# A change to a kernel

A Trainium2 kernel in raw Bass. Each change is traced through the code before it is run; then its result is given, and at the end why.

## The inputs

From the reference program:

~~~python
kernel_name = 'mk_seq_postln_d1_jaxref_r4_0c6e3d'
_drawn_inputs = setup_inputs
def setup_inputs(seed: int=0):
    np.random.seed(seed)
    _w = jnp.asarray
    def _L0_attn_setup():
        import jax, jax.numpy as jnp
        import numpy as np
        import math
        DIM = 256
        HEADS = 16
        HEAD_DIM = DIM // HEADS
        B, N = (1, 1024)
        key = jax.random.key(seed)
        k1, k2, k3, k4 = jax.random.split(key, 4)
        content = jax.random.normal(k1, (B, N, DIM), dtype=jnp.float32)
        Wq = jnp.eye(DIM, dtype=jnp.float32) + 0.02 * jax.random.normal(k2, (DIM, DIM), dtype=jnp.float32)
        Wk = jnp.eye(DIM, dtype=jnp.float32) + 0.02 * jax.random.normal(k3, (DIM, DIM), dtype=jnp.float32)
        Wv = jnp.eye(DIM, dtype=jnp.float32) + 0.02 * jax.random.normal(k4, (DIM, DIM), dtype=jnp.float32)
        return {'content': content, 'Wq': Wq, 'Wk': Wk, 'Wv': Wv}
    _L0_attn_in = _L0_attn_setup()
    def _L0_ffn_setup():
        import jax, jax.numpy as jnp
        import numpy as np
        import math
        DMODEL = 256
        DFF = 1024
        NUM_EXPERTS = 8
        TOPK = 2
        CAP_FACTOR = 1.25
        EPS = 1.1920929e-07
        def _trunc_normal(key, shape, fan_in, scale=1.0):
            std = scale * (1.0 / fan_in) ** 0.5
            return jax.random.truncated_normal(key, -2.0, 2.0, shape, jnp.float32) * std
        key = jax.random.key(seed)
        ks = jax.random.split(key, 5)
        return {'x': jax.random.normal(ks[0], (2, 512, DMODEL), jnp.float32), 'router_weight': _trunc_normal(ks[1], (NUM_EXPERTS, DMODEL), DMODEL), 'ff_pre_act_weight': _trunc_normal(ks[2], (NUM_EXPERTS, DFF, DMODEL), DMODEL), 'gate_weight': _trunc_normal(ks[3], (NUM_EXPERTS, DFF, DMODEL), DMODEL), 'ff_post_act_weight': _trunc_normal(ks[4], (NUM_EXPERTS, DMODEL, DFF), DFF)}
    _L0_ffn_in = _L0_ffn_setup()
    _d = {'L0_attn_content': _L0_attn_in['content'], 'L0_attn_Wq': _L0_attn_in['Wq'], 'L0_attn_Wk': _L0_attn_in['Wk'], 'L0_attn_Wv': _L0_attn_in['Wv'], 'L0_ffn_router_weight': _L0_ffn_in['router_weight'], 'L0_ffn_ff_pre_act_weight': _L0_ffn_in['ff_pre_act_weight'], 'L0_ffn_gate_weight': _L0_ffn_in['gate_weight'], 'L0_ffn_ff_post_act_weight': _L0_ffn_in['ff_post_act_weight']}
    _x0 = _d['L0_attn_content']
    _d['L0_attn_content'] = jax.random.normal(jax.random.fold_in(jax.random.key(seed), 1), (2, 2048, 256), dtype=_x0.dtype)
    del _x0
    return _d
def setup_inputs(seed=0):
    import zlib
    import numpy as np
    out = dict(_drawn_inputs(seed))
    spreads = {}
    factors = {}
    for name, (base, spread) in spreads.items():
        noise = np.random.default_rng([zlib.crc32(name.encode()), seed]).standard_normal(out[name].shape)
        drawn = base * np.exp(spread * noise) if base else spread * noise
        out[name] = jnp.asarray(drawn.astype(out[name].dtype))
    for name, factor in factors.items():
        out[name] = (out[name] * factor).astype(out[name].dtype)
    return out
~~~

## The kernel

This version passes the check below. Parts that the changes do not touch are left out, as marked.

~~~python
import concourse.bass as bass
from concourse import mybir
from contextlib import ExitStack
FP32 = mybir.dt.float32
BF16 = mybir.dt.bfloat16
FP32R = mybir.dt.float32r
I32 = mybir.dt.int32
U32 = mybir.dt.uint32
ALU = mybir.AluOpType
ACT = mybir.ActivationFunctionType
AX = mybir.AxisListType
P = 128
B, N, D = 2, 2048, 256
H, HD = 16, 16
T = B * N
NH = B * H
DC = D // P
TT = T // P
NT = N // P
BLK = 512
E, TOPK, F = 8, 2, 1024
FC = F // P
CAP = 1280
CT = CAP // P
GA = 512
GC = CAP - 2 * GA
NA, NC = GA // P, GC // P
NSLOT = E * CT
# ... lines 29 to 34 left out
NG = N // BLK
# ... lines 36 to 62 left out
GH = 4
NGP = NH // GH
GPB = H // GH
# ... lines 66 to 77 left out
SLOTS = score_slots()
NS = len(SLOTS)
# ... lines 80 to 101 left out
TURN_AT = (14, 35, 57, 93)
# ... lines 103 to 113 left out
    opened, last = set(), {}
# ... lines 115 to 137 left out
LW = 32
# ... lines 139 to 171 left out
        last = nc.vector.tensor_tensor(rstd, rstd, tmp, ALU.mult)
# ... lines 173 to 175 left out
def program(nc, x_tok, x_T, wq, wk, wv, wr_T, w1_T, wg_T, w2_T, out):
    ctx = ExitStack()
    with ctx:
        def sem(name):
            return ctx.enter_context(nc.semaphore(name))
        def sb(stack, name, shape, dt=FP32):
            return stack.enter_context(nc.sbuf_tensor(name, shape, dt))
        def ps(stack, name, shape, dt=FP32):
            return stack.enter_context(nc.psum_tensor(name, shape, dt))
# ... lines 185 to 189 left out
        ident = sb(ctx, "ident", [P, P])
        ones = sb(ctx, "ones", [P, P])
        before = sb(ctx, "before", [P, P])
        after = sb(ctx, "after", [P, 4, P])
        one_head = sb(ctx, "one_head", [P, DC, H], BF16)
        flag = sb(ctx, "flag", [1, 4], I32)
# ... lines 196 to 269 left out
        with ExitStack() as st, nc.Block() as block:
# ... lines 271 to 318 left out
            def _(sp):
# ... lines 320 to 337 left out
                for n in range(NB):
# ... lines 339 to 353 left out
                    b, cols = n // NG, slice(n % NG * BLK, (n % NG + 1) * BLK)
                    for i in range(2):
                        sp.wait_ge(proj_split, U + U * n + DC * (i + 1))
                        for s in range(3):
                            sp.dma_start(split_dram[i, s, b * D:(b + 1) * D, cols].rearrange("(c p) t -> p c t", p=P),
                                         parts[:, s, DC * i:DC * (i + 1), cols]).then_inc(parts_stored[n % NG], 16)
                    sp.wait_ge(v_read, 4 + 4 * (n + 1))
                    at = n % NG * 4 * VW
                    sp.dma_start(v_dram[b * GPB:(b + 1) * GPB, :, at:at + 4 * VW].rearrange("g p c -> p g c"),
                                 vst[:, n % NG].rearrange("p g t c -> p g (t c)")).then_inc(parts_stored[n % NG], 16)
# ... lines 364 to 367 left out
            def _(pe):
# ... lines 369 to 405 left out
                nc.tensor.matmul(proj[0:1, 0, 0:H], top[:], ident[0:H, 0:H], start=True, stop=True).then_inc(top_row, 1)
            @block.scalar
            def _(act):
                act.sem_inc(v_read, 4)
                def split_w(m):
                    act.wait_ge(w_loaded[m], 16)
                    nc.scalar.activation(w[0][:, m], w_in[:, m], ACT.Copy).then_inc(w_hi, 1)
                def split_x(n):
                    act.wait_ge(xT_loaded[n % XR], n // XR * 16 + 16)
                    for c in range(DC):
                        nc.scalar.activation(x[0][:, n % 2, c, :], xT[:, n % XR, c, :], ACT.Copy).then_inc(x_hi, 1)
                def one_block(b, i, j):
# ... lines 418 to 422 left out
                    cols = bass.ds(i * (2 * BLK) + j * BLK, BLK)
                    for u in range(U + 1):
                        at = i * (2 * U) + (b * (U * NB // B) + j * U + u)
                        if u < U:
                            act.wait_ge(proj_ready, at + 1)
                            nc.scalar.activation(sq[:, u, :], proj[:, u, :], ACT.Square).then_inc(sq_ready, 1)
                            nc.scalar.activation(parts[:, 0, u, cols], proj[:, u, :], ACT.Copy).then_inc(hi_ready, 1)
                        if u >= 1:
                            act.wait_ge(proj_read, at + U)
                            nc.scalar.activation(parts[:, 1, u - 1, cols], rest[:, (u - 1) % 2, :], ACT.Copy).then_inc(mid_ready, 1)
                    if (b, i, j) == (0, 0, 0):
                        act.wait_ge(none_ready, 4)
                    for t in range(4):
                        act.wait_ge(v_ready, i * 8 + (b * (4 * NB // B) + 4 * j + 2 * (t // 2) + 2))
                        nc.scalar.activation(vst[:, bass.ds(i * 2 + j, 1), :, t, :].rearrange("p o g (h c) -> p (o g) h c", c=HD + 1)[:, :, :, 0:HD],
                                             vps[:, t // 2, t % 2, :].rearrange("p (g h d) -> p g h d", g=GPB, h=GH),
                                             ACT.Copy).then_inc(v_read, 1)
# ... lines 440 to 447 left out
                nc.scalar.activation(shift[:, 1, 0:N - BLK], qn[:, 0:N - BLK], ACT.Identity, bias=k8[:], scale=0.125).then_inc(shift_ready, 1)
            @block.vector
            def _(dve):
# ... lines 451 to 460 left out
                def one_block(b, i, j):
# ... lines 462 to 474 left out
                    nc.vector.tensor_reduce(qm[:, bass.ds(i * 2 + j, 1)], norm[0:H, 0, :], AX.X, ALU.max).then_inc(norm_read, 1)
                    nc.vector.tensor_reduce(kn[:, bass.ds(i * 2 + j, 1)], norm[0:H, 1, :], AX.X, ALU.max).then_inc(norm_read, 1)
                    if not (b == B - 1 and i == (NB // B - 1) // 2 and j == 1):
                        copy_norms(bass.ds(i * (2 * BLK) + j * BLK, BLK))
                def copy_norms(cols):
                    nc.vector.tensor_copy(qn[:, cols], norm[0:H, 0, :]).then_inc(norm_read, 1)
# ... lines 481 to 504 left out
                nc.vector.tensor_scalar(flag[0:1, 0:1], topr[:], BOUND_MAX, None, ALU.is_gt).then_inc(flag_ready, 1)
                nc.vector.tensor_scalar(shift[:, 1, N - BLK:N], norm[0:H, 0, :], kmax[:], 0.125, ALU.add, ALU.mult).then_inc(shift_ready, 1)
# ... lines 507 to 509 left out
        with ExitStack() as st, nc.Block() as block:
# ... lines 511 to 543 left out
            def _(pe):
                pe.wait_ge(flag_ready, 1)
                loose = pe.value_load(flag[0:1, 0:1], min_val=0, max_val=1)
                with pe.If(loose > 0):
                    with pe.Fori(0, NH) as n:
# ... lines 549 to 556 left out
                        nc.tensor.matmul(m_ps[0:NT, 0:P], m_sb[:], ident[:], start=True, stop=True).then_inc(g_row, 1)
            @block.vector
            def _(dve):
                dve.wait_ge(flag_ready, 1)
                loose = dve.value_load(flag[0:1, 0:1], min_val=0, max_val=1)
# ... lines 562 to 574 left out
        scores_ready, exp_done, pv_done = sem("scores_ready"), sem("exp_done"), sem("pv_done")
        out_copied, out_turned, out_read = sem("out_copied"), sem("out_turned"), sem("out_read")
        x_summed, group_done, hidden_ready, hid_used, dve3 = sem("x_summed"), sem("group_done"), sem("hidden_ready"), sem("hid_used"), sem("dve3")
        x_loaded = sem("x_loaded")
        attn_added, st_ready = sem("attn_added"), sem("st_ready")
        wr_loaded, wr_summed, wc_ready = sem("wr_loaded"), sem("wr_summed"), sem("wc_ready")
        wc_cleared, first_scale, first_h = sem("wc_cleared"), sem("first_scale"), sem("first_h")
# ... lines 582 to 585 left out
        x_sb = ctx.enter_context(nc.sbuf_tensor("x_sb", [P, TT, D], FP32, side="right"))
        x_at = nc.sbuf_top
        def kept(name, shape, dt=FP32):
            return ctx.enter_context(nc.sbuf_tensor(name, shape, dt, side="right"))
# ... lines 590 to 599 stand in the diff
            hidden = sb(st, "hidden", [P, GH, 4, P])
            o_sb = sb(st, "o_sb", [P, O_RING, BLK])
            num = sb(st, "num", [P, NT, GH, HD + 1])
            attn = sb(st, "attn", [P, NT, GH * HD])
            sums = sb(st, "sums", [P, 2, NT + 3, GH])
            den = sb(st, "den", [P, NT, GH])
# ... lines 606 to 611 stand in the diff
                sp.dma_start(wr[:], wr_T.rearrange("(c p) e -> p c e", p=P)).then_inc(wr_loaded, 16)
                for n in range(NG):
                    sp.wait_ge(parts_stored[n], 16 * 7 * B)
# ... lines 615 to 621 left out
                sp.dma_start(x_sb[:], x_tok.rearrange("(t p) d -> p t d", p=P)).then_inc(x_loaded, 16)
                sp.wait_ge(shift_stored[1], 16)
                for gg in range(2, NGP):
                    sp.wait_ge(scores_ready, (gg - 1) * NS)
# ... lines 626 to 630 left out
                sp.wait_ge(first_h, NT)
                sp.dma_start(h_view[:, 0:NT, :], x_sb[:, 0:NT, :]).then_inc(h_stored, 16)
                sp.dma_start(acc_view[:, 0:NT, :], x_sb[:, 0:NT, :]).then_inc(acc_stored, 16)
                sp.wait_ge(scores_ready, (NGP - 1) * NS)
                load_up(sp, 0)
            @block.gpsimd
            def _(pool):
                for n in range(NG):
                    pool.wait_ge(parts_stored[n], 16 * 7 * B)
                pool.memset(wc[:], 0.0).then_inc(wc_cleared, 1)
# ... lines 641 to 643 left out
                for gg in range(NGP - 1):
                    pool.wait_ge(group_done, gg + 1)
                    b, at = gg // GPB, gg % GPB * GH * HD
                    cols = x_sb[:, b * NT:(b + 1) * NT, at:at + GH * HD]
                    nc.gpsimd.tensor_tensor(cols, cols, attn[:], ALU.add).then_inc(attn_added, 1)
                    if gg == SCALE_GROUP - 1:
                        pool.wait_ge(first_scale, 1)
                        for t in range(NT):
                            nc.gpsimd.tensor_scalar(x_sb[:, t, :], x_sb[:, t, :], mean_a[:, t:t + 1], rstd_a[:, t:t + 1],
                                                    ALU.subtract, ALU.mult).then_inc(first_h, 1)
            @block.tensor
            def _(pe):
                def fill(gg, t):
                    kind, m, h = SLOTS[t]
                    j = gg % 2
                    if gg * NS + t >= S_RING:
                        pe.wait_ge(exp_done, gg * NS + t + 1 - S_RING)
# ... lines 661 to 677 left out
                def products(gg, m, i):
                    if i == 0:
                        pe.wait_ge(exp_done, gg * NS + AT["K", m, GH - 1] + 1)
                        if m == 0:
                            pe.wait_ge(v_loaded[gg % 2], 16 * (gg // 2 + 1))
                    for n, (g, k, at, col, w) in enumerate(PIECES_OF[m][i]):
# ... lines 684 to 686 left out
                        if first and gg * NG + g >= O_RING:
                            pe.wait_ge(out_read, gg * NG + g + 1 - O_RING)
# ... lines 689 to 693 left out
                def hide(gg, g, part):
                    if part == 0:
                        pe.wait_ge(hidden_ready, 2 * GH * (gg * NG + g + 1))
# ... lines 697 to 702 left out
                def turn(gg, g, _):
                    pe.wait_ge(out_copied, gg * NG + g + 1)
                    for q in range(4):
                        last = nc.tensor.transpose(o_ps[g % O_RING][:, q * P:(q + 1) * P], o_sb[:, g % O_RING, q * P:(q + 1) * P], ident[:])
                    last.then_inc(out_turned, 1)
                WORK = {"pv": products, "hide": hide, "turn": turn}
                def sum_router():
                    pe.wait_ge(wr_loaded, 16)
                    for c in range(DC):
                        last = nc.tensor.matmul(o_ps[1][:, 0:E], ones[:], wr[:, c, :], start=(c == 0), stop=(c == DC - 1), skip_group_check=True)
                    last.then_inc(wr_summed, 1)
                for gg in range(NGP + 1):
                    if gg < NGP:
# ... lines 716 to 720 left out
                    for t in range(NS):
                        if gg == 0 and t == AT["K", 1, 1]:
                            pe.wait_ge(a_loaded[1], 16 * A_DMAS)
                        if gg < NGP:
                            fill(gg, t)
                        for back, work, x, i in AFTER[t]:
                            if 0 <= gg - back < NGP:
# ... lines 728 to 733 stand in the diff
                    for t, (kind, m, h) in enumerate(SLOTS):
                        src = scores[t % S_RING]
                        act.wait_ge(scores_ready, gg * NS + t + 1)
                        if kind == "K":
                            if h == 0 and gg * NK + m >= 2:
                                act.wait_ge(pv_done, gg * NK + m - 1)
                                if m - 2 in DIAG:
                                    act.wait_ge(hidden_ready, 2 * GH * (gg * NG + DIAG.index(m - 2) + 1))
                            w = sum(u[3] for u in KT[m])
                            dst = probs[:, m % 2 * GH + h, 0:w]
                        else:
# ... lines 745 to 747 left out
                            if n == 0:
                                for k in range(NG):
                                    act.wait_ge(parts_stored[k], 16 * 7 * B)
# ... lines 751 to 756 stand in the diff
                def mask(gg, g, h):
                    m = DIAG[g]
                    if h == 0 and gg * NG + g >= 1:
                        dve.wait_ge(hid_used, gg * NG + g)
                    dve.wait_ge(exp_done, gg * NS + AT["K", m, h] + 1)
                    tile = probs[:, m % 2 * GH + h, :]
                    three = tile.rearrange("p (r c) -> p r c", c=BLK)[:, :, 0:P]
# ... lines 764 to 766 left out
                def sum_up(gg, n, _):
                    m, h = QUERIES[n]
                    at = gg * NQS + n
                    if at == 0:
                        dve.wait_ge(fills_ready, 2)
                        dve.wait_ge(parts_stored[NG - 1], 16 * 7 * B)
                    dve.wait_ge(exp_done, gg * NS + AT["Q", m, h] + 1)
# ... lines 774 to 776 left out
                def take(gg, g, _):
                    if g + 1 < NG:
                        dve.wait_ge(hid_used, gg * NG + g + 1)
                    else:
                        dve.wait_ge(pv_done, (gg + 1) * NK)
                    nc.vector.tensor_copy(o_sb[:, g % O_RING, :], o_ps[g % O_RING][:]).then_inc(out_copied, 1)
                def gather(gg, g, _):
                    if g == 0 and gg:
                        dve.wait_ge(group_done, gg)
                    dve.wait_ge(out_turned, gg * NG + g + 1)
                    turned = o_ps[g % O_RING][:].rearrange("p (q h c) -> p q h c", q=4, h=GH)[:, :, :, 0:HD + 1]
                    nc.vector.tensor_copy(num[:, 4 * g:4 * g + 4, :, :], turned).then_inc(out_read, 1)
                def finish(gg, _, __):
                    if gg:
                        dve.wait_ge(attn_added, gg)
                    dve.wait_ge(x_summed, (gg + 1) * NQS)
                    dve.wait_ge(out_read, (gg + 1) * NG)
# ... lines 794 to 816 left out
                for gg in range(NGP):
                    for back, work, x, i in DVE_ORDER:
                        if 0 <= gg - back < NGP:
# ... lines 820 to 826 left out
                        if gg >= GPB and back == 0 and work == "sum" and x % 4 == 3 and measured < NT:
                            if measured == 0:
                                dve.wait_ge(attn_added, GPB)
                            nc.vector.bn_stats(stats[:, measured, :], x_sb[:, measured, :]).then_inc(st_ready, 1)
# ... lines 831 to 833 left out
                last = NGP - 1
                sum_up(last, NQS - 2, 0)
                take(last, NG - 1, 0)
                sum_up(last, NQS - 1, 0)
                gather(last, NG - 1, 0)
                finish(last, 0, 0)
                dve.wait_ge(group_done, NGP)
                cols = x_sb[:, NT:TT, (GPB - 1) * GH * HD:GPB * GH * HD]
                nc.vector.tensor_tensor(cols, cols, attn[:], ALU.add).then_inc(attn_added, 1)
# ... lines 843 to 858 stand in the diff
        w1_hi, w1_split, w2_hi, w2_split = sem("w1_hi"), sem("w1_split"), sem("w2_hi"), sem("w2_split")
        xt_ready, xt_hi, xt_split = sem("xt_ready"), sem("xt_hi"), sem("xt_split")
        y_cleared, row_set = sem("y_cleared"), sem("row_set")
# ... lines 862 to 872 left out
        LASTJ = 1
        TURN_AT_F = 4
        BEFORE = slice(0, TT + NA + NC)
# ... lines 876 to 880 left out
        with ExitStack() as st, nc.Block() as block:
            assert nc.sbuf_base == att_at
# ... lines 883 to 889 left out
            slot_row = sb(st, "slot_row", [P, NSLOT], U32)
            slot_w = sb(st, "slot_w", [P, NSLOT])
            row = [sb(st, f"row{j}", [P, CT], U32) for j in range(2)]
# ... lines 893 to 897 left out
            hT = [sb(st, f"hT{j}", [P, DC, GT * P]) for j in range(2)]
            lT = sb(st, "lT", [P, B, GB * P])
# ... lines 900 to 925 left out
            in_q = [sb(st, f"in_q{j}", [P, OHP, NSLOT]) for j in range(2)]
            marks = [sb(st, f"marks{j}", [P, OHP, 2, NSLOT]) for j in range(2)]
# ... lines 928 to 935 left out
            def over_old(where, name, shape, dt):
# ... lines 937 to 940 left out
                t = nc.alloc_sbuf_tensor_at(name, shape, dt, offset=spot[where])
# ... lines 942 to 947 left out
            mid = [over_old("route", f"mid{j}", [P, GA], FP32) for j in range(2)]
            assert spot["x"] <= x_at + 4 * TT * D and spot["route"] <= nc.sbuf_base
            xt_ps = [ps(st, f"xt_ps{j}", [P, GA]) for j in range(2)]
# ... lines 951 to 957 stand in the diff
            list_ps = y_ps[:, 3, 0:2 * NSLOT]
            last_ps = [y_ps[:, 0, :], xt_ps[0][:, 0:D], y_ps[:, 2, :], xt_ps[1][:, 0:D]]
# ... lines 960 to 963 left out
            ALL = slice(0, TT)
            def of_batch(b):
                return slice(b * NT, (b + 1) * NT)
# ... lines 967 to 970 left out
            def of_piece(n):
                k, part = PIECES[n]
                return k, slice(part * OHP, (part + 1) * OHP)
# ... lines 974 to 993 left out
            def _(sp):
                def load_down(sp, e):
                    sp.dma_start(raw2[:], w2_T[bass.ds(e, 1)].rearrange("o (c p) d -> p (o c) d", p=P)).then_inc(r2_loaded, 16)
                load_down(sp, 0)
                sp.wait_ge(h_by_act, NT)
                sp.dma_start(h_view[:, of_batch(1), :], x_sb[:, of_batch(1), :]).then_inc(h_stored, 16)
                sp.dma_start(acc_view[:, of_batch(1), :], x_sb[:, of_batch(1), :]).then_inc(acc_stored, 16)
# ... lines 1001 to 1009 left out
                sp.wait_ge(added, 16 * CT * (E - 1))
# ... lines 1011 to 1021 left out
                sp.wait_ge(rows_stored, 16 * CT)
            @block.gpsimd
            def _(pool):
                pool.iota(ids_i[:], pattern=[[P, TT]], base=-T, channel_multiplier=1).then_inc(iota_ready, 1)
# ... lines 1026 to 1034 left out
                for j in range(2):
                    pool.memset(y[j][:, 2 * NA:CT, :], 0.0).then_inc(y_cleared, 1)
                def split_down(i, j):
                    pool.wait_ge(r2_loaded, count(16, i, j, 16))
# ... lines 1039 to 1058 stand in the diff
                            pool.indirect_dma_start(out=others[:, t, :], out_offset=None, in_=acc_dram[:, :],
                                                    in_offset=bass.IndirectOffsetOnAxis(ap=row[LASTJ][:, t:t + 1], axis=0),
                                                    bounds_check=T - 1, oob_is_err=False).then_inc(acc_of_rows[n], 16)
                    def scatter(tiles):
                        for t in tiles:
                            pool.indirect_dma_start(out=out[:, :], out_offset=bass.IndirectOffsetOnAxis(ap=row[LASTJ][:, t:t + 1], axis=0),
                                                    in_=y[LASTJ][:, t, :], in_offset=None, bounds_check=T - 1,
                                                    oob_is_err=False).then_inc(rows_stored, 16)
                    fetch_acc(range(NA), 0)
                    fetch_acc(range(2 * NA, CT), 1)
# ... lines 1069 to 1077 left out
                    scatter(range(2 * NA, CT))
                    for tiles in LAST_TILES:
                        pool.wait_ge(row_by_dve, tiles[-1] + 1)
                        scatter(range(NA + tiles[0], NA + tiles[-1] + 1))
                def body(i, j, prep):
# ... lines 1083 to 1089 stand in the diff
                                                    in_=y[j][:, t, :], in_offset=None, bounds_check=T - 1, oob_is_err=False,
                                                    compute_op=ALU.add).then_inc(added, 16)
                    pool.wait_ge(y_done, count(2 * NA, i, j, 2 * NA))
# ... lines 1093 to 1096 left out
                    add(range(2 * NA, CT))
# ... lines 1098 to 1102 left out
                    pool.wait_ge(added, count(16 * CT, i, j, 16 * CT))
                    pool.sem_inc(expert_over, 1)
                experts(pool, body)
            def prefix_products(tiles):
                flat = keep[:, tiles, :].rearrange("p t e -> p (t e)")
                nc.tensor.matmul(pf_ps[:, 0, tiles, :].rearrange("p t e -> p (t e)"), before[:], flat, start=True, stop=True, skip_group_check=True)
# ... lines 1109 to 1134 stand in the diff
                        pe.wait_ge(wgt_ready, OHP * (n + 1))
                    for t in range(OHP):
# ... lines 1137 to 1153 stand in the diff
                    list_piece(n, 0)
                pe.wait_ge(over_ready, 1)
                too_many = pe.value_load(flag[0:1, 1:2], min_val=0, max_val=1)
                with pe.If(too_many > 0):
# ... lines 1158 to 1167 left out
                def turn(j, g):
                    for c in range(DC):
                        for t in range(NA):
                            last = nc.tensor.transpose(xt_ps[c][:, t * P:(t + 1) * P], xin[j][:, g * NA + t, c * P:(c + 1) * P], ident[:])
                        last.then_inc(xt_ready, 1)
                def up(n, f, x, cols):
                    for k in range(2):
                        for c in range(DC):
                            for a, b in PAIRS:
                                last = nc.tensor.matmul(up_ps[n % 2][:, k, 0:cols.stop - cols.start], wup[a][:, k, c, f * P:(f + 1) * P], x[b][:, c, cols],
# ... lines 1178 to 1193 left out
                def body(i, j, prep):
# ... lines 1195 to 1197 left out
                    for g in range(2):
                        if g == 1:
                            with pe.If(has > 0):
                                pe.wait_ge(mul_done, count(2 * FC, i, j, FC + 2))
                                pe.wait_ge(c_xt_split, before_it * DC + DC)
                                for f in range(FC):
                                    if f >= 2:
                                        pe.wait_ge(c_mul_done, before_it * FC + (f - 1))
                                    up(f, f, xTC, slice(0, GC)).then_inc(c_up_ready, 1)
# ... lines 1207 to 1211 left out
                        for f in range(FC):
                            if g == 0 and f == TURN_AT_F:
                                pe.wait_ge(xrest_loaded[j], i * (16 * (CT - NA)) + 16 * (CT - NA))
                                turn(j, 1)
                            pe.wait_ge(mul_done, count(2 * FC, i, j, g * FC + f + 1))
                            up(f, f, xT, slice(g * GA, (g + 1) * GA)).then_inc(up_ready, 1)
# ... lines 1218 to 1245 left out
            def _(act):
                def turn_hi(i, j, g):
                    for c in range(DC):
                        act.wait_ge(xt_ready, count(4, i, j, g * DC + c + 1))
                        nc.scalar.activation(xT[0][:, c, g * GA:(g + 1) * GA], xt_ps[c][:], ACT.Copy).then_inc(xt_hi, 1)
                def split_up(i, j):
                    act.wait_ge(r1_loaded, count(32, i, j, 32))
                    for n in range(2 * DC):
                        split_up_piece(n)
                def split_up_piece(n):
                    k, c = n // DC, n % DC
# ... lines 1257 to 1268 stand in the diff
                    if n >= 2:
                        act.wait_ge(list_ready, n - 1)
# ... lines 1271 to 1284 stand in the diff
                act.wait_ge(logit_off, 1)
                nc.scalar.activation(probs[:], work[:], ACT.Exp).then_inc(p_exp, 1)
                for t in range(NT + NT // 4, TT):
# ... lines 1288 to 1304 left out
                of_act += [(row_tile, t) for t in [*range(NA), *range(2 * NA, CT)]]
                def body(i, j, prep):
                    for g in range(2):
                        if g == 1:
                            has, before_it = extra(act, i, j)
                            with act.If(has > 0):
                                for c in range(DC):
                                    act.wait_ge(c_xt_ready, before_it * DC + (c + 1))
                                    nc.scalar.activation(xTC[0][:, c, :], xt_ps[c][:, 0:GC], ACT.Copy).then_inc(c_xt_hi, 1)
                                for f in range(FC + 1):
# ... lines 1315 to 1319 left out
                                    if f >= 1:
                                        act.wait_ge(c_mul_done, before_it * FC + f)
                                        nc.scalar.activation(mid2[0][:, f - 1, 0:GC], mid[(f - 1) % 2][:, 0:GC], ACT.Copy).then_inc(c_mid_hi, 1)
                        for f in range(FC + 1):
# ... lines 1324 to 1327 left out
                            if f >= 1:
                                act.wait_ge(mul_done, count(2 * FC, i, j, g * FC + f + 2))
                                nc.scalar.activation(mid2[0][:, f - 1, :], mid[(f - 1) % 2][:], ACT.Copy).then_inc(mid_hi, 1)
# ... lines 1331 to 1346 left out
            def _(dve):
                link = chain(dve, dve4)
                link.skip(links_before[0])
                def measure_h():
                    tiles = of_batch(1)
                    dve.wait_ge(attn_added, NGP)
                    for t in range(NT, TT):
                        nc.vector.bn_stats(stats[:, t, :], x_sb[:, t, :]).then_inc(st_ready, 1)
# ... lines 1355 to 1389 left out
                def mark(n, round):
# ... lines 1391 to 1396 left out
                    nc.vector.tensor_tensor(in_q[n % 2][:], each(upward[:, 0:NSLOT], tiles), wide(at_q[:, k, tiles], NSLOT), ALU.is_equal).then_inc(eq_ready, 1)
# ... lines 1398 to 1401 left out
                    nc.vector.tensor_tensor(marks[n % 2][:, :, 0, :], in_q[n % 2][:], wide(ids[:, tiles], NSLOT), ALU.mult).then_inc(id_ready, 1)
                def route():
# ... lines 1404 to 1406 left out
                    dve.wait_ge(lg_ready, 1)
# ... lines 1408 to 1410 left out
                    dve.wait_ge(lg_ready, 2)
# ... lines 1412 to 1433 left out
                def split_up(i, j):
                    for n in range(2 * DC):
                        k, c = n // DC, n % DC
                        dve.wait_ge(w1_hi, count(4, i, j, n + 1))
                        nc.vector.tensor_tensor(wup[1][:, k, c, :], raw1[:, k, c, :], wup[0][:, k, c, :].bitcast(FP32), ALU.subtract).then_inc(w1_split, 1)
                measure_h()
                route()
                link(nc.vector.tensor_scalar(big[0][:], total[0:1, :], float(2 * GA), None, ALU.is_gt))
# ... lines 1442 to 1447 left out
                nc.vector.tensor_tensor(more_before[:], src[:], big[0][:], ALU.subtract).then_inc(more_ready, 1)
                link(nc.vector.tensor_reduce(over[:], total[:], AX.X, ALU.max))
                nc.vector.tensor_scalar(flag[0:1, 1:2], over[0:1, :], float(CAP), None, ALU.is_gt).then_inc(over_ready, 1)
# ... lines 1451 to 1460 stand in the diff
                    link5(nc.vector.tensor_tensor(wm[:], pick[0][:], wide(wgt[:, 0, :]), ALU.mult))
                    link5(nc.vector.tensor_tensor(work[:], pick[1][:], wide(wgt[:, 1, :]), ALU.mult))
                    link5(nc.vector.tensor_tensor(wm[:], wm[:], work[:], ALU.add))
# ... lines 1464 to 1467 left out
                    with dve.Fori(0, TAU_BITS) as i:
# ... lines 1469 to 1477 left out
                        nc.vector.scalar_tensor_tensor(step_i[:], cand_ps, float(CAP), bit_f[:], ALU.is_ge, ALU.mult).then_inc(dve5, 1)
# ... lines 1479 to 1490 left out
                    link5(nc.vector.scalar_tensor_tensor(wm[:], pos[:], float(CAP), keep[:], ALU.is_lt, ALU.mult))
                    nc.vector.tensor_tensor(keep[:], work[:], wm[:], ALU.add).then_inc(keep_ready, 1)
                    prefixes(link5, 3, ALL)
                    link5(nc.vector.scalar_tensor_tensor(pos[:], pos[:], -float(E * CAP), keep[:], ALU.add, ALU.mult))
                    link5(nc.vector.tensor_scalar(pos[:], pos[:], float(E * CAP), None, ALU.add))
# ... lines 1496 to 1500 left out
                    places(link5, ALL)
                    dve.wait_ge(places_ready, 2)
# ... lines 1503 to 1510 stand in the diff
                def split_down(i, j):
                    dve.wait_ge(w2_hi, count(1, i, j, 1))
                    nc.vector.tensor_tensor(w2[1][:], raw2[:], w2[0][:].bitcast(FP32), ALU.subtract).then_inc(w2_split, 1)
                def turn_lo(i, j, g):
                    for c in range(DC):
                        dve.wait_ge(xt_hi, count(4, i, j, g * DC + c + 1))
                        cols = slice(g * GA, (g + 1) * GA)
                        nc.vector.tensor_tensor(xT[1][:, c, cols], xt_ps[c][:], xT[0][:, c, cols].bitcast(FP32), ALU.subtract).then_inc(xt_split, 1)
# ... lines 1519 to 1566 left out
                def body(i, j, prep):
                    dve.wait_ge(expert_over, i * 2 + (j + 1))
                    nc.vector.tensor_copy(wt2[j][:], slot_w[:, bass.ds((i * 2 + j) * CT, CT)]).then_inc(wt_set, 1)
                    dve.wait_ge(wt_set, i * 2 + (j + 2))
                    for g in range(2):
                        if g == 1:
                            with dve.If(has > 0):
# ... lines 1574 to 1586 left out
                                for t in range(NC):
                                    leave(j, 2 * NA + t, y_ps[:, t, :], prep).then_inc(c_y_done, 1)
# ... lines 1589 to 1634 left out
                        for t in range(NA):
                            leave(j, g * NA + t, y_ps[:, t, :], prep).then_inc(y_done, 1)
# ... lines 1637 to 1661 left out
~~~

## The check

Each version is built for the chip and then run in the instruction-level simulator with its race detector on. The run must end, and the outputs must be finite and agree with the reference within bounds. A version can fail by a data race, a semaphore race, a deadlock, NaN or inf, wrong values, a read of memory that it has not written, or a refusal by the build. The simulator fills memory that was never written with NaN and refuses most reads of bytes that still belong to an earlier tile.

## Change 1, to the kernel above

~~~diff
--- before.py
+++ after.py
@@ -590,10 +590,44 @@
         wr, wc = kept("wr", [P, DC, E]), kept("wc", [P, DC, LW])
         mean_a, var_a, rstd_a, half_a, tmp_a = (kept(f"{x}_a", [P, NT]) for x in ("mean", "var", "rstd", "half", "tmp"))
         links_before = []
+        hT_ready, hT_by_act, lT_ready, lT_copied, lg_ready = sem("hT_ready"), sem("hT_by_act"), sem("lT_ready"), sem("lT_copied"), sem("lg_ready")
+        GT = 4
+        GB = NT // GT
+        NGR = B * GB
+        def turn_tokens(pe, g, hT_ps):
+            if g >= 2:
+                pe.wait_ge(hT_by_act, DC * (g - 1))
+            for c in range(DC):
+                for t in range(GT):
+                    last = nc.tensor.transpose(hT_ps[g % 2][:, c, t * P:(t + 1) * P], x_sb[:, GT * g + t, c * P:(c + 1) * P], ident[:])
+                last.then_inc(hT_ready, 1)
+        def logits(pe, g, hT, lT_ps):
+            pe.wait_ge(hT_by_act, DC * (g + 1))
+            cols = slice(g % GB * P, (g % GB + 1) * P)
+            for c in range(DC):
+                for t in range(GT):
+                    last = nc.tensor.matmul(lT_ps[LW * t:LW * (t + 1), cols], wc[:, c, :], hT[g % 2][:, c, t * P:(t + 1) * P],
+                                            start=(c == 0), stop=(c == DC - 1), skip_group_check=True)
+            last.then_inc(lT_ready, 1)
+        def by_token(pe, b, lT, lg_ps):
+            pe.wait_ge(lT_copied, b + 1)
+            for n in range(GB):
+                last = nc.tensor.transpose(lg_ps[:, n * P:(n + 1) * P], lT[:, n * P:(n + 1) * P], ident[:])
+            last.then_inc(lg_ready, 1)
+        def copy_hT(act, g, hT, hT_ps):
+            if g >= 2:
+                act.wait_ge(lT_ready, g - 1)
+            for c in range(DC):
+                act.wait_ge(hT_ready, DC * g + c + 1)
+                nc.scalar.activation(hT[g % 2][:, c, :], hT_ps[g % 2][:, c, :], ACT.Copy).then_inc(hT_by_act, 1)
+        def copy_lT(act, b, lT, lT_ps):
+            act.wait_ge(lT_ready, GB * (b + 1))
+            nc.scalar.activation(lT, lT_ps, ACT.Copy).then_inc(lT_copied, 1)
         with ExitStack() as st, nc.Block() as block:
             probs = sb(st, "probs", [P, P_RING, KSPAN])
             probs_at = nc.sbuf_base - 4 * P_RING * KSPAN
             expq = sb(st, "expq", [P, X_RING, KSPAN])
+            aq1_at = nc.sbuf_base
             aq = [aq0, sb(st, "aq1", [P, GH, N], BF16)]
             ak = [ak0, sb(st, "ak1", [P, GH, N], BF16)]
             v4 = [v4_0, sb(st, "v4_1", [P, VCOLS])]
@@ -606,6 +640,10 @@
             inv = sb(st, "inv", [P, NT, GH])
             scores = [ps(st, f"scores{j}", [P, KSPAN]) for j in range(S_RING)]
             o_ps = [ps(st, f"o_ps{j}", [P, BLK]) for j in range(O_RING)]
+            hT_a = [nc.alloc_sbuf_tensor_at(f"hT_a{j}", [P, DC, GT * P], FP32, offset=aq1_at + 4 * j * DC * GT * P) for j in range(2)]
+            lT_a = nc.alloc_sbuf_tensor_at("lT_a", [P, GB * P], FP32, offset=aq1_at + 8 * DC * GT * P)
+            hT_ps_a = [scores[j][:, BLK:(1 + DC) * BLK].rearrange("p (c t) -> p c t", c=DC) for j in range(2)]
+            lT_ps_a, first_lg = o_ps[0][:], scores[0][:, 0:BLK]
             @block.sync
             def _(sp):
                 load_columns(sp, aq[0], ak[0], slice(1, GH), slice(BLK, N), a_loaded[1])
@@ -728,6 +766,16 @@
                                 WORK[work](gg - back, x, i)
                         if (gg, t) == (0, 10):
                             sum_router()
+                        if (gg, t) == (NGP, TURN_AT[NG - 1] - NS - 1):
+                            pe.wait_ge(first_h, NT)
+                            pe.wait_ge(exp_done, NGP * NS)
+                            turn_tokens(pe, 0, hT_ps_a)
+                pe.wait_ge(out_read, NGP * NG - 1)
+                for g in range(1, GB + 1):
+                    if g < GB:
+                        turn_tokens(pe, g, hT_ps_a)
+                    logits(pe, g - 1, hT_a, lT_ps_a)
+                by_token(pe, 0, lT_a, first_lg)
             @block.scalar
             def _(act):
                 for gg in range(NGP):
@@ -751,6 +799,9 @@
                             w = sum(u[3] for u in QT[m])
                             dst = expq[:, n % X_RING, 0:w]
                         nc.scalar.activation(dst, src[:, 0:w], ACT.Exp, scale=HD ** -0.5).then_inc(exp_done, 1)
+                for g in range(GB):
+                    copy_hT(act, g, hT_a, hT_ps_a)
+                copy_lT(act, 0, lT_a[:], lT_ps_a)
             @block.vector
             def _(dve):
                 LINKS = 3
@@ -843,16 +894,12 @@
         att.close()
         dve5 = sem("dve5")
         scale_found, h_by_act = sem("scale_found"), sem("h_by_act")
-        hT_ready, hT_by_act, lT_ready, lT_copied, lg_ready = sem("hT_ready"), sem("hT_by_act"), sem("lT_ready"), sem("lT_copied"), sem("lg_ready")
         logit_off, p_exp = sem("logit_off"), sem("p_exp")
         iota_ready, keep_ready, prefix_ready = sem("iota_ready"), sem("keep_ready"), sem("prefix_ready")
         over_ready, cand_ready, cand_count = sem("over_ready"), sem("cand_ready"), sem("cand_count")
         places_ready, eq_ready, id_ready, wgt_ready, list_ready = (sem("places_ready"), sem("eq_ready"), sem("id_ready"), sem("wgt_ready"),
                                                                    sem("list_ready"))
         lists_read, more_ready = sem("lists_read"), sem("more_ready")
-        GT = 4
-        GB = NT // GT
-        NGR = B * GB
         PIECES = [(k, part) for part in range(TT // OHP) for k in range(TOPK)]
         NP = len(PIECES)
         xin_loaded, xrest_loaded = ([sem(f"{s}_loaded{j}") for j in range(2)] for s in ("xin", "xrest"))
@@ -951,7 +998,7 @@
             up_ps = [ps(st, f"up_ps{j}", [P, 2, GA]) for j in range(2)]
             y_ps = ps(st, "y_ps", [P, 4, D])
             hT_ps = up_ps
-            lT_ps = [y_ps[:, 2 * b:2 * b + 2, :].rearrange("p a d -> p (a d)") for b in range(B)]
+            lT_ps = y_ps[:, 2:4, :].rearrange("p a d -> p (a d)")
             lg_ps = [xt_ps[b][:].rearrange("p (t k) -> p t k", k=LW)[:, :, 0:E] for b in range(B)]
             pf_ps = y_ps[:, 0:2, :].rearrange("p a d -> p (a d)").rearrange("p (k t e) -> p k t e", k=2, e=E)
             cand_ps = y_ps[:, 2, 0:E]
@@ -1039,20 +1086,22 @@
                     pool.sem_inc(pool_went_on, 1)
                     nc.gpsimd.tensor_copy(w2[0][:], raw2[:]).then_inc(w2_hi, 1)
                 split_down(0, 0)
-                def fetch(j, e, rows_set):
+                def set_rows(j, e, rows_set):
                     nc.gpsimd.tensor_copy(row[j][:], slot_row[:, bass.ds(e * CT, CT)]).then_inc(row_set, 1)
                     pool.wait_ge(row_set, rows_set)
                     pool.sem_inc(pool_went_on, 1)
+                def fetch(j, rows):
                     for tiles, done in ((range(NA), xin_loaded[j]), (range(NA, CT), xrest_loaded[j])):
                         for t in tiles:
                             pool.indirect_dma_start(out=xin[j][:, t, :], out_offset=None, in_=h_dram[:, :],
-                                                    in_offset=bass.IndirectOffsetOnAxis(ap=row[j][:, t:t + 1], axis=0),
+                                                    in_offset=bass.IndirectOffsetOnAxis(ap=rows[:, t:t + 1], axis=0),
                                                     bounds_check=T - 1, oob_is_err=False).then_inc(done, 16)
                 pool.wait_ge(y_cleared, 2)
                 pool.wait_ge(h_stored, 16 * B)
                 pool.wait_ge(acc_stored, 16 * B)
                 pool.wait_ge(lists_read, 1)
-                fetch(0, 0, 1)
+                fetch(0, slot_row[:, 0:CT])
+                set_rows(0, 0, 1)
                 def last_rows():
                     def fetch_acc(tiles, n):
                         for t in tiles:
@@ -1083,7 +1132,8 @@
                     if not prep:
                         last_rows()
                         return
-                    fetch(1 - j, i * 2 + (j + 1), i * 2 + (j + 2))
+                    set_rows(1 - j, i * 2 + (j + 1), i * 2 + (j + 2))
+                    fetch(1 - j, row[1 - j])
                     def add(tiles):
                         for t in tiles:
                             pool.indirect_dma_start(out=acc_dram[:, :], out_offset=bass.IndirectOffsetOnAxis(ap=row[j][:, t:t + 1], axis=0),
@@ -1109,26 +1159,6 @@
                 return nc.tensor.matmul(pf_ps[:, 1, tiles, :].rearrange("p t e -> p (t e)"), ones[:], flat, start=True, stop=True, skip_group_check=True)
             @block.tensor
             def _(pe):
-                def turn_tokens(g):
-                    if g >= 2:
-                        pe.wait_ge(hT_by_act, DC * (g - 1))
-                    for c in range(DC):
-                        for t in range(GT):
-                            last = nc.tensor.transpose(hT_ps[g % 2][:, c, t * P:(t + 1) * P], x_sb[:, GT * g + t, c * P:(c + 1) * P], ident[:])
-                        last.then_inc(hT_ready, 1)
-                def logits(g):
-                    pe.wait_ge(hT_by_act, DC * (g + 1))
-                    b, cols = g // GB, slice(g % GB * P, (g % GB + 1) * P)
-                    for c in range(DC):
-                        for t in range(GT):
-                            last = nc.tensor.matmul(lT_ps[b][LW * t:LW * (t + 1), cols], wc[:, c, :], hT[g % 2][:, c, t * P:(t + 1) * P],
-                                                    start=(c == 0), stop=(c == DC - 1), skip_group_check=True)
-                    last.then_inc(lT_ready, 1)
-                def by_token(b):
-                    pe.wait_ge(lT_copied, b + 1)
-                    for n in range(GB):
-                        last = nc.tensor.transpose(xt_ps[b][:, n * P:(n + 1) * P], lT[:, b, n * P:(n + 1) * P], ident[:])
-                    last.then_inc(lg_ready, 1)
                 def list_piece(n, round):
                     pe.wait_ge(id_ready, n + 1 + round * NP)
                     if round == 0:
@@ -1137,17 +1167,13 @@
                         last = nc.tensor.matmul(list_ps, in_p[n % 2][:, t, :], marks[n % 2][:, t, :, :].rearrange("p v s -> p (v s)"),
                                                 start=(n == 0 and t == 0), stop=(t == OHP - 1), skip_group_check=True)
                     last.then_inc(list_ready, 1)
-                pe.wait_ge(first_h, NT)
-                for g in range(NGR + 1):
-                    if g == GB:
-                        pe.wait_ge(attn_added, NGP)
+                pe.wait_ge(attn_added, NGP)
+                for g in range(GB, NGR + 1):
                     if g < NGR:
-                        turn_tokens(g)
-                    if g > 0:
-                        logits(g - 1)
-                    if g == GB + 1:
-                        by_token(0)
-                by_token(1)
+                        turn_tokens(pe, g, hT_ps)
+                    if g > GB:
+                        logits(pe, g - 1, hT, lT_ps)
+                by_token(pe, 1, lT[:, 1, :], xt_ps[1])
                 pe.wait_ge(keep_ready, 1)
                 prefix_products(ALL).then_inc(prefix_ready, 1)
                 for n in range(NP):
@@ -1257,12 +1283,6 @@
                     nc.scalar.activation(wup[0][:, k, c, :], raw1[:, k, c, :], ACT.Copy).then_inc(w1_hi, 1)
                 def normalise_h(t):
                     nc.scalar.activation(x_sb[:, t, :], x_sb[:, t, :], ACT.Identity, bias=nbias[:, t:t + 1], scale=rstd[:, t:t + 1]).then_inc(h_by_act, 1)
-                def copy_hT(g):
-                    if g >= 2:
-                        act.wait_ge(lT_ready, g - 1)
-                    for c in range(DC):
-                        act.wait_ge(hT_ready, DC * g + c + 1)
-                        nc.scalar.activation(hT[g % 2][:, c, :], hT_ps[g % 2][:, c, :], ACT.Copy).then_inc(hT_by_act, 1)
                 def weights(n):
                     k, tiles = of_piece(n)
                     act.wait_ge(eq_ready, n + 1)
@@ -1271,14 +1291,9 @@
                     for t in range(OHP):
                         nc.scalar.activation(marks[n % 2][:, t, 1, :], in_q[n % 2][:, t, :], ACT.Copy,
                                              scale=kept_w[:, k, tiles.start + t:tiles.start + t + 1]).then_inc(wgt_ready, 1)
-                def copy_lT(b):
-                    act.wait_ge(lT_ready, GB * (b + 1))
-                    nc.scalar.activation(lT[:, b, :], lT_ps[b], ACT.Copy).then_inc(lT_copied, 1)
-                for g in range(NGR):
-                    copy_hT(g)
-                    if g == GB:
-                        copy_lT(0)
-                copy_lT(1)
+                for g in range(GB, NGR):
+                    copy_hT(act, g, hT, hT_ps)
+                copy_lT(act, 1, lT[:, 1, :], lT_ps)
                 act.wait_ge(scale_found, 1)
                 for t in range(NT, NT + NT // 4):
                     normalise_h(t)
@@ -1451,10 +1466,10 @@
                 dve.wait_ge(places_ready, 1)
                 for n in range(NP):
                     mark(n, 0)
-                split_up(0, 0)
-                dve.wait_ge(more_ready, 1)
-                dve.wait_ge(over_ready, 1)
-                too_many = dve.value_load(flag[0:1, 1:2], min_val=0, max_val=1)
+                    if n == 1:
+                        dve.wait_ge(more_ready, 1)
+                        dve.wait_ge(over_ready, 1)
+                        too_many = dve.value_load(flag[0:1, 1:2], min_val=0, max_val=1)
                 dve.wait_ge(list_ready, NP)
                 with dve.If(too_many > 0):
                     link5 = chain(dve, dve5)
@@ -1503,8 +1518,9 @@
                     for n in range(NP):
                         mark(n, 1)
                     dve.wait_ge(list_ready, 2 * NP)
+                nc.vector.tensor_scalar(slot_row[:], list_ps[:, 0:NSLOT], float(T), None, ALU.add).then_inc(lists_read, 1)
                 nc.vector.tensor_copy(slot_w[:], list_ps[:, NSLOT:2 * NSLOT]).then_inc(wt_set, 1)
-                nc.vector.tensor_scalar(slot_row[:], list_ps[:, 0:NSLOT], float(T), None, ALU.add).then_inc(lists_read, 1)
+                split_up(0, 0)
                 dve.sem_inc(mul_done, 2)
                 dve.sem_inc(mid_split, 2)
                 dve.sem_inc(y_done, NA)
~~~

### Trace

1. Hunks in order.
- H1: semaphores `hT_ready`, `hT_by_act`, `lT_ready`, `lT_copied`, `lg_ready`, constants GT=4, GB=4, NGR=8 and five helpers move ahead of the attention block; `aq1_at` is recorded.
- H2: `hT_a[0..1]` and `lT_a` alias `aq1`; `hT_ps_a`, `first_lg` are views of `scores[0..1]`; `lT_ps_a` is `o_ps[0]`.
- H3: PE runs the batch-0 router steps at the end of the attention block.
- H4: ACT runs `copy_hT` g=0..3 and `copy_lT(0)` after its exp loop.
- H5, H6: old definitions removed; `lT_ps` becomes `y_ps[:, 2:4]`.
- H7, H8: Pool `fetch` is split; the first fetch takes offsets from `slot_row`.
- H9, H10: FFN-block PE handles only g=4..7; the `first_h` wait goes.
- H11, H12: FFN-block ACT handles only g=4..7 and `copy_lT(1)`.
- H13, H14: DVE loads `too_many` after mark 1; `slot_row` is written before `slot_w`; `split_up(0, 0)` moves later.

2. SBUF aliases. `aq1` is 4×2048×2 = 16384 bytes. Each `hT_a` is 2×512×4 = 4096 bytes, at offsets 0 and 4096; `lT_a` is 2048 bytes at 8·2·4·128 = 8192, ending at 10240. All lie inside `aq1`. Is `aq1` still read? The last group is gg=7, j=1, and `fill` (body left out) uses j. ACT writes `hT_a` only after its exp loop, whose last instruction waited `scores_ready` ≥ 8·NS, so the score matmuls that read `aq1` have completed. The loads of `aq1` precede those matmuls.

3. PSUM views. `mask` views a `probs` row as `(r c)` with c=BLK and calls it `three`, which points to KSPAN = 1536 fp32, three banks per `scores` tile. `hT_ps_a[j]` is columns 512:1536, banks 1 and 2; `first_lg` is bank 0. With O_RING=2 (`o_ps[1]` exists) and two score tiles the total is 6+2 = 8 banks. PE writes these after `pe.wait_ge(exp_done, NGP * NS)`, so ACT's last reads of `scores` are done.

4. Placement of the first turn. `TURN_AT[3]` = 93; the condition is t = 92 − NS at gg=8. NS is left out. Since 57 and 93 are slots in a schedule with a `back` offset, 93 lies past NS, and t falls in range for NS between 47 and 92. All `fill` calls belong to gg<8, so `exp_done` = 8·NS needs those, and `pv_done` and `hidden_ready` for m−2, which the passing order already issues before or around the last fills. `first_h` = 16 comes from Pool at gg = SCALE_GROUP−1 < 7, earlier than the tail. No cycle appears.

5. `o_ps[0]` as logit target. Does PE overwrite it while attention still uses it? `pe.wait_ge(out_read, NGP * NG - 1)` is 31. `gather` increments once per g: (7,2) gives 31, (7,3) gives 32. With O_RING=2, g=2 uses `o_ps[0]` and g=3 uses `o_ps[1]`. So 31 means the last DVE read of `o_ps[0]` is complete, and the outstanding `gather(7,3)` reads another bank. `turn(7,3)` is issued in the loop before the wait, one slot after the inserted turn, so DVE is not starved.

6. Semaphore run, attention block. `turn_tokens(0)`: hT_ready 1,2. g=1: turn gives 3,4; `logits(0)` waits hT_by_act ≥2, lT_ready 1. g=2: turn waits hT_by_act ≥2 before reusing `hT_ps_a[0]`; `logits(1)` waits 4. g=3: turn waits 4; `logits(2)` waits 6. g=4: `logits(3)` waits 8, lT_ready 4. ACT `copy_hT(2)` waits lT_ready ≥1 before overwriting `hT_a[0]`, `copy_hT(3)` waits 2; hT_ready waits are 2g+c+1. While ACT reads bank c=0, PE writes bank c=1, a different bank. `copy_lT(0)` waits lT_ready 4; `by_token(0)` waits lT_copied 1 and gives lg_ready 1. Each semaphore has one incrementing engine. Within `logits`, the four t groups sit in four quadrants, which the Trainium skill, page "PSUM — Partial Sum Buffer", states are independent. `wc` is read without a printed `wc_ready` wait; whether PE waits for it earlier is in left-out lines, and the removed FFN code carried no such wait.

7. FFN block counts. g=4: turn waits hT_by_act ≥6 (value 8), hT_ready 9,10. g=5: turn waits 8, `logits(4)` waits 10, columns 0:128. g=7: turn waits 12. g=8: `logits(7)` waits 16, lT_ready 8; `copy_lT(1)` waits 8; `by_token(1)` waits lT_copied 2, lg_ready 2. `copy_hT(4)` waits hT_ready 9. The counts continue without a gap.

8. Who writes the batch-0 logits that `route` reads? `lg_ps = [xt_ps[b][:]...]` is unchanged. The removed `by_token(0)` wrote `xt_ps[0]`. The new one writes `first_lg` = `scores[0][:, 0:BLK]`, a tensor of the closed attention block. No hunk touches `route`, and `first_lg` is not used in the FFN block. After `dve.wait_ge(lg_ready, 1)` DVE therefore reads `lg_ps[0]`, that is `xt_ps[0]`. The other printed writers of `xt_ps[0]` are `turn` in the expert body and `last_ps`, both after routing. `scores0` is the first printed PSUM allocation of the attention block and `xt_ps0` [P, 512] the first printed one of the FFN block, so both plausibly start at bank 0 and the values would coincide physically; no assert ties them. Either way the bytes were written under the name `scores0`, not `xt_ps0`. The check refuses most reads of bytes that still belong to an earlier tile. The reading line itself (1408 to 1410) is left out, but `lg_ps` is the only logit view defined and `lg_ps[0]` has no earlier writer. If the banks differ, the read is still of foreign bytes.

9. Pool. `fetch(0, slot_row[:, 0:CT])` follows `pool.wait_ge(lists_read, 1)`, which DVE raises on the `slot_row` write; the dtype is U32 as for `row`. `set_rows(0, 0, 1)` waits row_set ≥1 before `add` uses `row[0]`. In the body `set_rows` precedes `fetch`, as before. `pool_went_on` gets the same number of increments.

10. DVE reorder. `over_ready` and `more_ready` are raised by DVE's own earlier instructions, so the waits at n=1 are met. `too_many` is a loaded value used after mark NP−1. `slot_w` is read in the body, after a wait on `wt_set` ahead of the body. `split_up(0, 0)` waits `w1_hi` from ACT, which the earlier position also needed; PE's use waits on `w1_split` in left-out lines. With `lists_read` now ahead of the `slot_w` copy, PE's next write of `y_ps[:, 3]` follows `mul_done` from later DVE work.

11. Weighing. Steps 2 to 7 close on printed waits, with the `wc` order unseen. Step 8 holds on every schedule: the first batch-0 logit read in `route` touches `xt_ps[0]`, unwritten under that name since its allocation. The forecast is a refused read of bytes belonging to the earlier `scores0` tile. The version would pass only if raw PSUM allocation carried the bytes over without that ownership check and the two tiles share bank 0.

Verdict before the run: it reads memory that it has not written, or goes out of bounds (chance of passing: 36 in 100).

### Result

The version read memory that it had not written, or went out of bounds.

~~~text
RuntimeError: Attempt to read data for psum tensor xt_ps0 (id: 10) accessed memory that's potentially conflicting with
  - scores0 (line 184, 
~~~

## Why change 1 failed

Another version passed the same check. Against the failing version:

~~~diff
--- before.py
+++ after.py
@@ -589,6 +589,7 @@
             return ctx.enter_context(nc.sbuf_tensor(name, shape, dt, side="right"))
         wr, wc = kept("wr", [P, DC, E]), kept("wc", [P, DC, LW])
         mean_a, var_a, rstd_a, half_a, tmp_a = (kept(f"{x}_a", [P, NT]) for x in ("mean", "var", "rstd", "half", "tmp"))
+        lT_0 = kept("lT_0", [P, NT // 4 * P])
         links_before = []
         hT_ready, hT_by_act, lT_ready, lT_copied, lg_ready = sem("hT_ready"), sem("hT_by_act"), sem("lT_ready"), sem("lT_copied"), sem("lg_ready")
         GT = 4
@@ -641,9 +642,8 @@
             scores = [ps(st, f"scores{j}", [P, KSPAN]) for j in range(S_RING)]
             o_ps = [ps(st, f"o_ps{j}", [P, BLK]) for j in range(O_RING)]
             hT_a = [nc.alloc_sbuf_tensor_at(f"hT_a{j}", [P, DC, GT * P], FP32, offset=aq1_at + 4 * j * DC * GT * P) for j in range(2)]
-            lT_a = nc.alloc_sbuf_tensor_at("lT_a", [P, GB * P], FP32, offset=aq1_at + 8 * DC * GT * P)
             hT_ps_a = [scores[j][:, BLK:(1 + DC) * BLK].rearrange("p (c t) -> p c t", c=DC) for j in range(2)]
-            lT_ps_a, first_lg = o_ps[0][:], scores[0][:, 0:BLK]
+            lT_ps_a = o_ps[0][:]
             @block.sync
             def _(sp):
                 load_columns(sp, aq[0], ak[0], slice(1, GH), slice(BLK, N), a_loaded[1])
@@ -775,7 +775,6 @@
                     if g < GB:
                         turn_tokens(pe, g, hT_ps_a)
                     logits(pe, g - 1, hT_a, lT_ps_a)
-                by_token(pe, 0, lT_a, first_lg)
             @block.scalar
             def _(act):
                 for gg in range(NGP):
@@ -801,7 +800,7 @@
                         nc.scalar.activation(dst, src[:, 0:w], ACT.Exp, scale=HD ** -0.5).then_inc(exp_done, 1)
                 for g in range(GB):
                     copy_hT(act, g, hT_a, hT_ps_a)
-                copy_lT(act, 0, lT_a[:], lT_ps_a)
+                copy_lT(act, 0, lT_0[:], lT_ps_a)
             @block.vector
             def _(dve):
                 LINKS = 3
@@ -1171,7 +1170,9 @@
                 for g in range(GB, NGR + 1):
                     if g < NGR:
                         turn_tokens(pe, g, hT_ps)
-                    if g > GB:
+                    if g == GB:
+                        by_token(pe, 0, lT_0, xt_ps[0])
+                    else:
                         logits(pe, g - 1, hT, lT_ps)
                 by_token(pe, 1, lT[:, 1, :], xt_ps[1])
                 pe.wait_ge(keep_ready, 1)
~~~

The failing version moves the batch-0 transpose into the attention block: `by_token(pe, 0, lT_a, first_lg)` with `first_lg` = `scores[0][:, 0:BLK]`. The FFN block keeps `lg_ps = [xt_ps[b][:]...]`, and its PE code calls only `by_token(pe, 1, lT[:, 1, :], xt_ps[1])`. No printed line writes `xt_ps[0]` before routing; the printed call of `turn`, which writes it, stands in the expert body. The reader is likely `route` after `dve.wait_ge(lg_ready, 1)`; its line is left out and the message names only the tensors. The rule comes from the check and the message: most reads of bytes last written under an earlier tensor's name, here `scores0`, are refused. In the original kernel `by_token(0)` wrote `xt_ps[b]` itself.

The passing version cures it. `lT_0` is a `kept` tensor of 16 // 4 × 128 = 512 columns that outlives the block, `copy_lT(act, 0, lT_0[:], lT_ps_a)` fills it, and `by_token(pe, 0, lT_0, xt_ps[0])` at `g == GB` writes the bytes under the name that is read, after `lT_copied` ≥ 1.

On a chip (not run) the outcome is unclear: the message shows the two tensors overlap, and the Trainium skill, page "PSUM — Partial Sum Buffer", states that PSUM data persists, so the logits would be there if `xt_ps0` covers exactly columns 0:512 of `scores0`. The offsets are not printed.

The trace in hindsight. Step 8 decided it: `first_lg` is written under `scores0`, while `lg_ps[0]` reads `xt_ps[0]`, which has no earlier writer. The message settles two doubts: the ownership check does apply to raw PSUM tensors across blocks, and `xt_ps0` overlaps `scores0`; it does not show that both start at the same bank. Several steps rested on left-out lines: step 3 inferred KSPAN = 1536 and O_RING = 2, step 4 guessed the range of NS and SCALE_GROUP, step 6 left the `wc` wait open, and step 8 did not see the reading line. The passing version keeps the placement and waits of steps 3 to 6, except that `first_lg` is gone and `by_token` for batch 0, with its `lT_copied` wait, moves to the FFN block.

To carry over. When a producer moves into an earlier block whose tensors are released before the consumer runs, follow each later read back to a write under the same tensor name. A result that crosses the block boundary is best kept in a tensor that lives across it.
